# A change to a kernel

A Trainium2 kernel in Tile for eight cores. Each change is traced through the code before it is run; then its result is given, and at the end why.

## The inputs

From the reference program:

~~~python
kernel_name = 'mk_seq_postln_d1_jaxref_r4_790da4'
~~~

The reference program's inputs, by name, type and shape, before any split over the cores:

~~~text
L0_attn_x: bfloat16 [2, 2048, 256]
L0_attn_norm_w: bfloat16 [256]
L0_attn_norm_b: bfloat16 [256]
L0_attn_in_proj_w: bfloat16 [1024, 256]
L0_attn_conv_w: bfloat16 [512, 1, 4]
L0_attn_conv_b: bfloat16 [512]
L0_attn_x_proj_w: bfloat16 [33, 512]
L0_attn_dt_w: bfloat16 [512, 1]
L0_attn_dt_b: bfloat16 [512]
L0_attn_A_log: bfloat16 [512, 16]
L0_attn_D_skip: bfloat16 [512]
L0_attn_out_proj_w: bfloat16 [256, 512]
L0_ffn_router_w: bfloat16 [256, 8]
L0_ffn_router_b: bfloat16 [8]
L0_ffn_w1: bfloat16 [8, 256, 1024]
L0_ffn_b1: bfloat16 [8, 1024]
L0_ffn_w2: bfloat16 [8, 1024, 256]
L0_ffn_b2: bfloat16 [8, 256]
~~~

## The kernel

This version passes the check below.

~~~python
import numpy as np
import ml_dtypes
from concourse import mybir
import concourse.bass as bass
F = mybir.dt.float32
B = mybir.dt.bfloat16
A = mybir.ActivationFunctionType
O = mybir.AluOpType
ALL = [list(range(8))]
NP = 4
T = 128
CAP = 640
NE = 8
def input_shard_spec():
    return {}
def _consts():
    ident = np.eye(128, dtype=np.float32)
    tri = np.triu(np.ones((128, 128), np.float32))
    red = np.zeros((128, 256), np.float32)
    for dd in range(8):
        red[dd * 16:dd * 16 + 16, 120 + dd] = 1
    ind = np.zeros((128, 4, 128), np.float32)
    for q in range(4):
        ind[q, q, :] = 1
    ones = np.ones((128, 128), np.float32)
    one32 = np.zeros((128, 128), np.float32)
    one32[32] = 1
    c = np.concatenate([ident, 2 * ident, tri, ones, red, ind.reshape(128, -1), one32], 1)
    return c.astype(ml_dtypes.bfloat16)
def _percore():
    t = np.zeros((8, 128, 160), np.float32)
    for r in range(8):
        t[r, :, 0] = 1.0 if r > 0 else 0.0
        for q in range(r):
            t[r, q, 32:160] = 1.0
    return t.astype(ml_dtypes.bfloat16)
def kernel(tc, ins, outs):
    nc = tc.nc
    v, s, g, pe = nc.vector, nc.scalar, nc.gpsimd, nc.tensor
    I = {k[3:] if k.startswith("L0_") else k: a[tuple(slice(None) for _ in a.shape)] for k, a in ins.items()}
    pid = nc.sync.partition_id()
    cdram = nc.inline_tensor(_consts(), name="ctab")
    pdram = nc.inline_tensor(_percore(), name="ptab")
    from contextlib import ExitStack
    with ExitStack() as st:
        cp = st.enter_context(tc.sbuf_pool(name="const", bufs=1))
        wk = st.enter_context(tc.sbuf_pool(name="work", bufs=2))
        sc = st.enter_context(tc.sbuf_pool(name="scan", bufs=3))
        pc3 = st.enter_context(tc.sbuf_pool(name="piece", bufs=4))
        tp = st.enter_context(tc.sbuf_pool(name="tmp", bufs=1))
        ps_gen = st.enter_context(tc.psum_pool(name="psg", bufs=6))
        ps_y = st.enter_context(tc.psum_pool(name="psy", bufs=1))
        ps_o = st.enter_context(tc.psum_pool(name="pso", bufs=1))
        with tc.manual_schedule(engines={mybir.EngineType.Activation}):
            _body(tc, nc, I, outs, pid, cdram, pdram, cp, wk, sc, pc3, tp, ps_gen, ps_y, ps_o)
def _body(tc, nc, I, outs, pid, cdram, pdram, cp, wk, sc, pc3, tp, ps_gen, ps_y, ps_o):
    v, s, g, pe = nc.vector, nc.scalar, nc.gpsimd, nc.tensor
    def setE():
        s.preload_act_table_set("natural_log_exp_and_others")
    def setG():
        s.preload_act_table_set("gelu_and_others")
    setE()
    xf = I["attn_x"].flatten_outer_dims()
    xv = xf.rearrange("(p r t) d -> p r t d", p=NP, r=8)
    ct = cp.tile([128, 4 * 128 + 256 + 512 + 128], B, name="ct")
    ident, ident2, tri, ones = (ct[:, k * 128:(k + 1) * 128] for k in range(4))
    red = ct[:, 512:768]
    ind = ct[:, 768:1280].rearrange("p (q c) -> p q c", q=4)
    one32 = ct[:, 1280:1408]
    x_sb = cp.tile([128, NP, 256], B, name="x_sb")
    xh_sb = cp.tile([NP * 3, 256], B, name="xh_sb")
    vb = cp.tile([128, 16], B, name="vb")
    cw_b = cp.tile([128, 4, 4], B, name="cw_b")
    cbr = cp.tile([1, 512], B, name="cbr")
    dtr = cp.tile([1, 2, 512], B, name="dtr")
    al_b = cp.tile([128, 4, 2], B, name="al_b")
    pt = cp.tile([128, 160], B, name="pt")
    wi_n = wk.tile([128, 8, 256], B, name="wi_n", tag="oa", bufs=1)
    xw_n = wk.tile([33, 512], B, name="xw_n", tag="dl")
    wo_n = [wk.tile([128, 4, 128], B, name="wo_n", tag="hs", bufs=6) for _ in range(2)]
    wiv = I["attn_in_proj_w"].rearrange("(a p) d -> p a d", p=128)
    nc.scalar.dma_start(ct[:, :128], cdram[:, :128])
    nc.scalar.dma_start(wi_n[:, :4], wiv[:, :4])
    nc.sync.dma_start(x_sb[:, 0, :], xv[0, bass.ds(pid, 1), :, :].rearrange("o t d -> t (o d)"))
    nc.scalar.dma_start(vb[:, 0:2], I["attn_norm_w"].rearrange("(k p) -> p k", p=128))
    nc.scalar.dma_start(vb[:, 2:4], I["attn_norm_b"].rearrange("(k p) -> p k", p=128))
    nc.scalar.dma_start(cw_b[:], I["attn_conv_w"].rearrange("(a p) o k -> p a (o k)", p=128))
    prev = (pid + 7) % 8
    nc.sync.dma_start(xh_sb[0:3, :], xv[0, bass.ds(prev, 1), 125:128, :].rearrange("o t d -> (o t) d"))
    for p in range(1, NP):
        nc.sync.dma_start(xh_sb[3 * p:3 * p + 3, :], xf[bass.ds(pid * 128 + (p * 1024 - 3), 3), :])
    nc.sync.dma_start(x_sb[:, 1:, :], xv[1:, bass.ds(pid, 1), :, :].rearrange("p o t d -> t (p o) d"))
    nc.sync.dma_start(pt[:], pdram[bass.ds(pid, 1), :, :].rearrange("o p c -> p (o c)"))
    nc.scalar.dma_start(ct[:, 128:512], cdram[:, 128:512])
    nc.scalar.dma_start(wi_n[:, 4:], wiv[:, 4:])
    nc.scalar.dma_start(cbr[:], I["attn_conv_b"].rearrange("(o c) -> o c", o=1))
    nc.scalar.dma_start(xw_n[:], I["attn_x_proj_w"])
    g.dma_start(dtr[:, 0, :], I["attn_dt_w"].rearrange("c o -> o c"))
    g.dma_start(dtr[:, 1, :], I["attn_dt_b"].rearrange("(o c) -> o c", o=1))
    g.dma_start(vb[:, 4:8], I["attn_D_skip"].rearrange("(k p) -> p k", p=128))
    al = I["attn_A_log"].rearrange("(a s b d) n -> s (d n) a b", a=4, s=8, b=2)
    for b in range(2):
        nc.sync.dma_start(al_b[:, :, b], al[bass.ds(pid, 1), :, :, b].rearrange("o p a -> p (o a)"))
    g.dma_start(ct[:, 512:], cdram[:, 512:])
    for b in range(2):
        g.dma_start(wo_n[b][:], I["attn_out_proj_w"][b * 128:(b + 1) * 128, :].rearrange("p (a c) -> p a c", a=4))
    rw = cp.tile([128, 2, NE], B, name="rw")
    g.dma_start(rw[:], I["ffn_router_w"].rearrange("(k p) e -> p k e", p=128))
    rb = cp.tile([1, NE], B, name="rb")
    g.dma_start(rb[:], I["ffn_router_b"].rearrange("(o e) -> o e", o=1))
    bb = cp.tile([128, 2048], B, name="bb")
    g.memset(bb[:], 0.0)
    b1 = bb[:].rearrange("q (e h m) -> q e h m", e=NE, h=2)
    b2 = bb[:].rearrange("q (e d) -> q e d", e=NE)
    g.dma_start(b1[0:4], I["ffn_b1"].rearrange("e (h q m) -> q e h m", h=2, q=4))
    g.dma_start(b2[32:33], I["ffn_b2"].rearrange("(o e) d -> o e d", o=1))
    w1 = cp.tile([128, NE, 2, 1024], B, name="w1")
    w2 = cp.tile([128, NE, 8, 256], B, name="w2")
    pmask = pt[:, 0:1]
    ltsel = pt[:8, 32:160]
    def load_weights(c):
        e, w = 2 * (c % 4), c // 4
        if w == 0:
            nc.scalar.dma_start(w1[:, e:e + 2].rearrange("p e k h -> p (e k) h"),
                                I["ffn_w1"][e:e + 2].rearrange("e (k p) h -> p (e k) h", p=128))
        else:
            nc.scalar.dma_start(w2[:, e:e + 2].rearrange("p e q d -> p (e q) d"),
                                I["ffn_w2"][e:e + 2].rearrange("e (q p) d -> p (e q) d", p=128))
    for c in range(2):
        load_weights(c)
    eps = cp.tile([128, 1], F, name="eps")
    v.memset(eps[:], 1e-5)
    def tr_ps(shape):
        return ps_gen.tile(shape, B, name="g")
    def layer_stats(dst, src, P):
        st6 = wk.tile([P, 6], F, name="st6")
        v.bn_stats(st6[:], src)
        v.bn_aggr(dst, st6[:])
    mv = cp.tile([128, NP + 1, 2], F, name="mv")
    rs = cp.tile([128, NP + 1], F, name="rs")
    v.memset(mv[:], 1.0)
    layer_stats(mv[:, 0, :], x_sb[:, 0, :], 128)
    layer_stats(mv[:NP * 3, NP, :], xh_sb[:], NP * 3)
    s.activation(rs[:, 0:1], mv[:, 0, 1:2], A.Ln, bias=eps[:])
    s.activation(rs[:, 0:1], rs[:, 0:1], A.Exp, scale=-0.5)
    for p in range(1, NP):
        layer_stats(mv[:, p, :], x_sb[:, p, :], 128)
    s.activation(rs[:, 1:], mv[:, 1:, 1], A.Ln, bias=eps[:])
    s.activation(rs[:, 1:], rs[:, 1:], A.Exp, scale=-0.5)
    vf = cp.tile([128, 4], F, name="vf")
    v.tensor_copy(vf[:], vb[:, 0:4])
    nw, nb = vf[:, 0:2], vf[:, 2:4]
    xnh = cp.tile([NP * 3, 256], B, name="xnh")
    hT = cp.tile([128, 2, NP * 3], B, name="hT")
    def halo():
        v.tensor_scalar(xnh[:], xh_sb[:], mv[:NP * 3, NP, 0:1], rs[:NP * 3, NP:NP + 1], O.subtract, O.mult)
        ph = tr_ps([128, 2, 16])
        for k in range(2):
            pe.transpose(ph[:, k, :NP * 3], xnh[:, k * 128:(k + 1) * 128], ident[:NP * 3, :NP * 3])
        for k in range(2):
            v.tensor_scalar(hT[:, k, :], ph[:, k, :NP * 3], nw[:, k:k + 1], nb[:, k:k + 1], O.mult, O.add)
        for p in (0, 2):
            v.tensor_tensor(hT[:, :, 3 * p:3 * p + 3], hT[:, :, 3 * p:3 * p + 3], pmask[:, :, None].broadcast_to([128, 2, 3]), O.mult)
    PIECE = [dict() for _ in range(NP)]
    def preA(p):
        d = PIECE[p]
        xn = wk.tile([128, 256], B, name="xn")
        v.tensor_scalar(xn[:], x_sb[:, p, :], mv[:, p, 0:1], rs[:, p:p + 1], O.subtract, O.mult)
        pw = tr_ps([128, 2, 128])
        for k in range(2):
            pe.transpose(pw[:, k, :], xn[:, k * 128:(k + 1) * 128], ident)
        xT = wk.tile([128, 2, 131], B, name="xT")
        for k in range(2):
            s.activation(xT[:, k, 3:131], pw[:, k, :], A.Identity, bias=nb[:, k:k + 1], scale=nw[:, k:k + 1])
        yield
        v.tensor_copy(xT[:, :, 0:3], hT[:, :, 3 * p:3 * p + 3])
        xi = wk.tile([128, 4, 131], B, name="xi")
        for a2 in range(2):
            pi = ps_gen.tile([128, 2, 131], F, name="g")
            for b in range(2):
                a = 2 * a2 + b
                for k in range(2):
                    pe.matmul(pi[:, b], wiT[:, k, a * 128:(a + 1) * 128], xT[:, k], start=(b == 0 and k == 0), stop=(b == 1 and k == 1))
            s.activation(xi[:, 2 * a2:2 * a2 + 2], pi[:], A.Copy)
        yield
        pcv = ps_gen.tile([128, 4, 128], F, name="g")
        for a in range(4):
            for k in range(4):
                pe.matmul(pcv[:, a], diag[:, 4 * a + k, :], xi[:, a, k:k + 128], start=(a == 0 and k == 0), stop=False)
            pe.matmul(pcv[:, a], cbr[:, a * 128:(a + 1) * 128], ones[0:1, :], start=False, stop=a == 3)
        th = wk.tile([128, 4, 128], B, name="th")
        s.activation(th[:], pcv[:], A.Tanh)
        xc = wk.tile([128, 4, 128], B, name="xc")
        v.scalar_tensor_tensor(xc[:], th[:], 1.0, pcv[:], O.add, O.mult)
        yield
        pz = ps_gen.tile([128, 4, 128], F, name="g")
        for a in range(4):
            for k in range(2):
                pe.matmul(pz[:, a], wiT[:, k, 512 + a * 128:512 + (a + 1) * 128], xT[:, k, 3:131], start=(a == 0 and k == 0), stop=(a == 3 and k == 1))
        thz = wk.tile([128, 4, 128], B, name="thz", tag="th")
        s.activation(thz[:], pz[:], A.Tanh)
        sz = pc3.tile([128, 4, 128], B, name="sz")
        v.scalar_tensor_tensor(sz[:], thz[:], 1.0, pz[:], O.add, O.mult)
        yield
        px0 = ps_gen.tile([1, 128], F, name="g")
        for a in range(4):
            pe.matmul(px0[:], xwT[:, a, 0:1], xc[:, a], start=a == 0, stop=a == 3)
        xr = wk.tile([1, 128], B, name="xr")
        v.tensor_copy(xr[:], px0[:])
        bc = wk.tile([128, 2, 128], B, name="bc")
        pb = ps_gen.tile([128, 2, 128], F, name="g")
        for w in range(2):
            for a in range(4):
                pe.matmul(pb[:, w], wx[:, a, w, :], xc[:, a], start=(w == 0 and a == 0), stop=(w == 1 and a == 3))
        v.tensor_copy(bc[:], pb[:])
        d.update(xc=xc, xr=xr, bc=bc, sz=sz)
    early = [preA(0), preA(1)]
    setG()
    next(early[0])
    halo()
    next(early[1])
    wiT = cp.tile([128, 2, 1024], B, name="wiT")
    for hh in range(2):
        for k in range(2):
            pw = tr_ps([128, 4, 128])
            for a in range(4):
                pe.transpose(pw[:, a, :], wi_n[:, hh * 4 + a, k * 128:(k + 1) * 128], ident)
            v.tensor_scalar(wiT[:, k, hh * 512:(hh + 1) * 512], pw[:].rearrange("p a c -> p (a c)"), 1.0 if hh == 0 else 0.5, None, O.mult)
    v.tensor_scalar(cw_b[:], cw_b[:], 0.5, None, O.mult)
    diag = cp.tile([128, 16, 128], B, name="diag")
    v.tensor_tensor(diag[:], ident[:, None, :].broadcast_to([128, 16, 128]),
                    cw_b[:].rearrange("p a k -> p (a k)")[:, :, None].broadcast_to([128, 16, 128]), O.mult)
    v.tensor_scalar(cbr[:], cbr[:], 0.5, None, O.mult)
    xwT = cp.tile([128, 4, 33], B, name="xwT")
    px = tr_ps([128, 4, 64])
    for a in range(4):
        pe.transpose(px[:, a, :33], xw_n[:, a * 128:(a + 1) * 128], ident[:33, :33])
    v.tensor_copy(xwT[:], px[:, :, :33])
    wx = cp.tile([128, 4, 2, 128], B, name="wx")
    for q in range(2):
        for a in range(4):
            g.tensor_copy(wx[:, a, q, :].rearrange("p (d n) -> p d n", d=8),
                          xwT[:, a, None, 1 + 16 * q:17 + 16 * q].broadcast_to([128, 8, 16]))
    An = cp.tile([128, 8], F, name="An")
    woT = cp.tile([128, 4, 256], B, name="woT")
    def late_prep():
        s.activation(An[:], al_b[:].rearrange("p a b -> p (a b)"), A.Exp)
        v.tensor_scalar(An[:], An[:], -1.0, None, O.mult)
        for b in range(2):
            pw = tr_ps([128, 4, 128])
            for a in range(4):
                pe.transpose(pw[:, a, :], wo_n[b][:, a, :], ident)
            v.tensor_copy(woT[:, :, b * 128:(b + 1) * 128], pw[:])
    def preB(p):
        d = PIECE[p]
        xc, xr, bc = d["xc"], d["xr"], d["bc"]
        pv = ps_gen.tile([128, 4, 128], F, name="g")
        for a in range(4):
            pe.matmul(pv[:, a], dtr[:, 0, a * 128:(a + 1) * 128], xr[:], start=a == 0, stop=False)
            pe.matmul(pv[:, a], dtr[:, 1, a * 128:(a + 1) * 128], ones[0:1, :], start=False, stop=a == 3)
        ex = wk.tile([128, 4, 128], F, name="ex", bufs=1)
        s.activation(ex[:], pv[:], A.Abs)
        s.activation(ex[:], ex[:], A.Exp, scale=-1.0)
        s.activation(ex[:], ex[:], A.Ln, bias=1.0)
        dl = wk.tile([128, 4, 128], B, name="dl")
        v.scalar_tensor_tensor(dl[:], pv[:], 0.0, ex[:], O.max, O.add)
        dxs = wk.tile([128, 4, 128], B, name="dxs")
        v.tensor_tensor(dxs[:], dl[:], xc[:], O.mult)
        bca = pc3.tile([128, 8, 2, 128], B, name="bca", bufs=3)
        dla = pc3.tile([64, 8, 128], B, name="dla", bufs=2)
        dxa = pc3.tile([64, 8, 128], B, name="dxa", bufs=2)
        with tc.collective(replica_groups=ALL, shared_outs=[bca[:], dla[:], dxa[:]], sems=3) as cc:
            i0 = cc.remote_dma_broadcast_einops(bca[:].rearrange("p r q t -> p r (q t)"), bc[:].rearrange("p q t -> p (q t)"),
                                                remote_sem=cc.sems[0], repeat="R p f -> S p R f")
            pat = dict(rearrange="R (S j) a f -> S (a j) R f", sizes={"S": 8, "j": 16})
            i1 = cc.remote_dma_broadcast_einops(dla[:], dl[:], remote_sem=cc.sems[1], **pat)
            i2 = cc.remote_dma_broadcast_einops(dxa[:], dxs[:], remote_sem=cc.sems[2], **pat)
            cc.wait_inc(cc.sems[0], i0, acquire=[bca[:]])
            cc.wait_inc(cc.sems[1], i1, acquire=[dla[:]])
            cc.wait_inc(cc.sems[2], i2, acquire=[dxa[:]])
        xcD = pc3.tile([128, 4, 128], B, name="xcD")
        g.tensor_tensor(xcD[:], xc[:], vb[:, 4:8, None].broadcast_to([128, 4, 128]), O.mult)
        d.update(bca=bca, dla=dla, dxa=dxa, xcD=xcD)
    WL = [(0, 3), (0, 5), (0, 7), (1, 1), (1, 4), (1, 7)]
    def scanE(p):
        d = PIECE[p]
        d["da"], d["b"] = [], []
        for i in range(8):
            dx = sc.tile([128, 8, 128], B, name="dx")
            nc.sync.dma_start(dx[:].rearrange("p r t -> p (r t)"),
                              d["dxa"][8 * i:8 * i + 8].rearrange("p r t -> p (r t)")[:, None].broadcast_to([8, 16, 1024]))
            da = sc.tile([128, 1024], B, name="da", bufs=9)
            nc.sync.dma_start(da[:], d["dla"][8 * i:8 * i + 8].rearrange("p r t -> p (r t)")[:, None].broadcast_to([8, 16, 1024]))
            s.activation(da[:], da[:], A.Exp, scale=An[:, i:i + 1])
            if (p, i) in WL:
                load_weights(2 + WL.index((p, i)))
            b = sc.tile([128, 1024], B, name="b")
            eng = g if i % 8 != 7 else v
            eng.tensor_tensor(b[:].rearrange("p (r t) -> p r t", r=8), dx[:], d["bca"][:, :, 0, :], O.mult)
            d["da"].append(da)
            d["b"].append(b)
    hlast = [None] * 8
    def scanD(p):
        d = PIECE[p]
        py = ps_y.tile([128, 8, 64], F, name="py")
        for i in range(8):
            h_ = sc.tile([128, 1024], B, name="h", bufs=2)
            v.tensor_tensor_scan(h_[:], d["da"][i][:], d["b"][i][:], 0.0 if p % 2 == 0 else hlast[i], O.mult, O.add)
            if p % 2 == 0:
                hlast[i] = cp.tile([128, 1], F, name=f"hl{p}_{i}")[:]
                g.tensor_copy(hlast[i], h_[:, 1023:1024])
            hc = sc.tile([128, 8, 128], B, name="hc", bufs=2)
            v.tensor_tensor(hc[:], h_[:].rearrange("p (r t) -> p r t", r=8), d["bca"][:, :, 1, :], O.mult)
            for h in range(2):
                pe.matmul(py[:], red[:, 120 - 8 * i - 64 * h:248 - 8 * i - 64 * h], hc[:, :, 64 * h:64 * h + 64], start=(i == 0 and h == 0), stop=(i == 7 and h == 1))
        d["py"] = py
    cnts = []
    def post1(p):
        d = PIECE[p]
        ysb = wk.tile([128, 8, 64], B, name="ysb", bufs=1)
        v.tensor_copy(ysb[:], d["py"][:])
        ya = wk.tile([128, 8, 64], B, name="ya", bufs=1)
        with tc.collective(replica_groups=ALL, shared_outs=[ya[:]], sems=1) as cc:
            (r0,) = cc.sems
            inc = cc.remote_dma_broadcast_einops(
                ya[:], ysb[:], remote_sem=r0, rearrange="R (c j) S t -> S (R j) c t", sizes={"j": 16})
            cc.wait_inc(r0, inc, acquire=[ya[:]])
        gt = wk.tile([128, 4, 128], B, name="gt")
        for h in range(2):
            v.tensor_tensor(gt[:, :, 64 * h:64 * h + 64], ya[:, 4 * h:4 * h + 4, :], d["xcD"][:, :, 64 * h:64 * h + 64], O.add)
        v.tensor_tensor(gt[:], gt[:], d["sz"][:], O.mult)
        pa = ps_gen.tile([128, 256], F, name="g")
        for a in range(4):
            pe.matmul(pa[:], gt[:, a, :], woT[:, a, :], start=a == 0, stop=False)
        pe.matmul(pa[:], ident2, x_sb[:, p, :], start=False, stop=True)
        mvp = wk.tile([128, 2], F, name="mvp")
        layer_stats(mvp[:], pa[:], 128)
        r1 = wk.tile([128, 1], F, name="r1")
        s.activation(r1[:], mvp[:, 1:2], A.Ln, bias=eps[:])
        s.activation(r1[:], r1[:], A.Exp, scale=-0.5)
        x1 = wk.tile([128, 256], B, name="x1")
        v.tensor_scalar(x1[:], pa[:], mvp[:, 0:1], r1[:], O.subtract, O.mult)
        pw = tr_ps([128, 2, 128])
        for k in range(2):
            pe.transpose(pw[:, k, :], x1[:, k * 128:(k + 1) * 128], ident)
        x1T = wk.tile([128, 2, 128], B, name="x1T")
        v.tensor_copy(x1T[:], pw[:])
        pl_ = ps_gen.tile([128, NE], F, name="g")
        for k in range(2):
            pe.matmul(pl_[:], x1T[:, k, :], rw[:, k, :], start=k == 0, stop=False)
        pe.matmul(pl_[:], ones[0:1, :], rb[:], start=False, stop=True)
        lg = wk.tile([128, NE], F, name="lg")
        v.tensor_copy(lg[:], pl_[:])
        m8 = wk.tile([128, 8], F, name="m8")
        v.max(m8[:], lg[:])
        mk = wk.tile([128, NE], B, name="mk")
        v.tensor_scalar(mk[:], lg[:], m8[:, 1:2], None, O.is_ge)
        pcn = ps_gen.tile([1, NE], F, name="g")
        pe.matmul(pcn[:], ones[:, 0:1], mk[:], start=True, stop=True)
        cn = wk.tile([1, NE], B, name="cn")
        v.tensor_copy(cn[:], pcn[:])
        ca = cp.tile([8, NE], B, name=f"ca{p}")
        with tc.collective(replica_groups=ALL, shared_outs=[ca[:]], sems=1) as cc:
            (r0,) = cc.sems
            inc = cc.remote_dma_broadcast_einops(ca[:], cn[:], remote_sem=r0, repeat="R o e -> S (R o) e")
            cc.wait_inc(r0, inc, acquire=[ca[:]])
        cnts.append(ca)
        d.update(x1=x1, x1T=x1T, m8=m8, lg=lg, mk=mk, ca=ca)
    def post2(p):
        d = PIECE[p]
        m8, lg, mk, ca = d["m8"], d["lg"], d["mk"], d["ca"]
        nm = wk.tile([128, 1], F, name="nm")
        v.tensor_scalar(nm[:], m8[:, 0:1], -1.0, None, O.mult)
        sm = wk.tile([128, 1], F, name="sm")
        ge = wk.tile([128, NE], F, name="ge")
        s.activation(ge[:], lg[:], A.Exp, bias=nm[:], accum_out=sm[:])
        rc = wk.tile([128, 1], F, name="rc")
        v.reciprocal(rc[:], sm[:])
        gm = wk.tile([128, NE], F, name="gm")
        v.scalar_tensor_tensor(gm[:], ge[:], rc[:], mk[:], O.mult, O.mult)
        pp = ps_gen.tile([128, NE], F, name="g")
        pe.matmul(pp[:], tri, mk[:], start=True, stop=False)
        pe.matmul(pp[:], ltsel, ca[:], start=False, stop=p == 0)
        for q in range(p):
            pe.matmul(pp[:], ones[:8, :], cnts[q][:], start=False, stop=q == p - 1)
        w = wk.tile([128, NE], F, name="w")
        v.scalar_tensor_tensor(w[:], pp[:], CAP + 0.5, gm[:], O.is_lt, O.mult)
        d.update(w=w)
    def moeG(p):
        d = PIECE[p]
        d["hs"] = []
        for e in range(NE):
            for h in range(2):
                phh = ps_gen.tile([128, 4, 128], F, name="g")
                for q in range(4):
                    for k in range(2):
                        c = (h * 4 + q) * 128
                        pe.matmul(phh[:, q, :], w1[:, e, k, c:c + 128], d["x1T"][:, k, :], start=(q == 0 and k == 0), stop=False)
                pe.matmul(phh[:], b1[:, e, h, :], ind, start=False, stop=True)
                hs = wk.tile([128, 4, 128], B, name="hs", bufs=6)
                s.activation(hs[:], phh[:], A.Gelu)
                d["hs"].append(hs)
    def moeE(p):
        d = PIECE[p]
        acc = wk.tile([128, 256], F, name="acc")
        for e in range(NE):
            po = ps_o.tile([128, 256], F, name="po")
            for h in range(2):
                for q in range(4):
                    pe.matmul(po[:], d["hs"][2 * e + h][:, q, :], w2[:, e, h * 4 + q, :], start=(h == 0 and q == 0), stop=False)
            pe.matmul(po[:], one32, b2[:, e, :], start=False, stop=True)
            v.scalar_tensor_tensor(acc[:], po[:], d["w"][:, e:e + 1], d["x1"][:] if e == 0 else acc[:], O.mult, O.add)
        mv2 = wk.tile([128, 2], F, name="mv2")
        layer_stats(mv2[:], acc[:], 128)
        r2 = wk.tile([128, 1], F, name="r2")
        s.activation(r2[:], mv2[:, 1:2], A.Ln, bias=eps[:])
        s.activation(r2[:], r2[:], A.Exp, scale=-0.5)
        ot = wk.tile([128, 256], B, name="ot")
        v.tensor_scalar(ot[:], acc[:], mv2[:, 0:1], r2[:], O.subtract, O.mult)
        oa = wk.tile([128, 8, 256], B, name="oa", bufs=1)
        with tc.collective(replica_groups=ALL, shared_outs=[oa[:]], sems=1) as cc:
            (r0,) = cc.sems
            inc = cc.remote_dma_broadcast_einops(oa[:], ot[:], remote_sem=r0, repeat="R p f -> S p R f")
            cc.wait_inc(r0, inc, acquire=[oa[:]])
        of = outs[0][:, :, :].flatten_outer_dims().rearrange("(p r t) d -> p t r d", p=NP, r=8)
        nc.sync.dma_start(of[p], oa[:])
    def lock(*gens):
        gens = list(gens)
        while gens:
            gens = [q for q in gens if next(q, 0) is None]
    lock(*early)
    setE()
    preB(0)
    preB(1)
    late_prep()
    scanE(0)
    scanD(0)
    setG()
    lock(preA(2))
    setE()
    preB(2)
    scanE(1)
    for p in range(NP):
        post1(p)
        post2(p)
        if p + 1 < NP:
            scanD(p + 1)
        setG()
        if p == 0:
            lock(preA(3))
        moeG(p)
        setE()
        if p == 0:
            preB(3)
        if p + 2 < NP:
            scanE(p + 2)
        moeE(p)
~~~

## The check

Each version is built for the chip and then run in the instruction-level simulator with its race detector on. The run must end, and the outputs must be finite and agree with the reference within bounds. A version can fail by a data race, a semaphore race, a deadlock, NaN or inf, wrong values, a read of memory that it has not written, or a refusal by the build. The simulator fills memory that was never written with NaN and refuses most reads of bytes that still belong to an earlier tile. Tile gives a tile its slot at its first write; tiles of one tag take their slots in the order in which the code first writes them, while other ready work may be reordered; a deadlock over slots is found when the kernel is built.

## Change 1, to the kernel above

~~~diff
--- before.py
+++ after.py
@@ -76,8 +76,8 @@
     al_b = cp.tile([128, 4, 2], B, name="al_b")
     pt = cp.tile([128, 160], B, name="pt")
     wi_n = wk.tile([128, 8, 256], B, name="wi_n", tag="oa", bufs=1)
-    xw_n = wk.tile([33, 512], B, name="xw_n", tag="dl")
-    wo_n = [wk.tile([128, 4, 128], B, name="wo_n", tag="hs", bufs=6) for _ in range(2)]
+    xw_n = wk.tile([33, 512], B, name="xw_n", tag="k1", bufs=10)
+    wo_n = [wk.tile([128, 4, 128], B, name="wo_n", tag="k1", bufs=10) for _ in range(2)]
     wiv = I["attn_in_proj_w"].rearrange("(a p) d -> p a d", p=128)
     nc.scalar.dma_start(ct[:, :128], cdram[:, :128])
     nc.scalar.dma_start(wi_n[:, :4], wiv[:, :4])
@@ -115,7 +115,10 @@
     g.dma_start(b1[0:4], I["ffn_b1"].rearrange("e (h q m) -> q e h m", h=2, q=4))
     g.dma_start(b2[32:33], I["ffn_b2"].rearrange("(o e) d -> o e d", o=1))
     w1 = cp.tile([128, NE, 2, 1024], B, name="w1")
-    w2 = cp.tile([128, NE, 8, 256], B, name="w2")
+    pre_w = cp.tile([128, 4096], B, name="pre_w", tag="w2_3")
+    wiT = pre_w[:, :2048].rearrange("p (k c) -> p k c", k=2)
+    diag = pre_w[:, 2048:].rearrange("p (a c) -> p a c", a=16)
+    w2 = []
     pmask = pt[:, 0:1]
     ltsel = pt[:8, 32:160]
     def load_weights(c):
@@ -124,8 +127,9 @@
             nc.scalar.dma_start(w1[:, e:e + 2].rearrange("p e k h -> p (e k) h"),
                                 I["ffn_w1"][e:e + 2].rearrange("e (k p) h -> p (e k) h", p=128))
         else:
-            nc.scalar.dma_start(w2[:, e:e + 2].rearrange("p e q d -> p (e q) d"),
-                                I["ffn_w2"][e:e + 2].rearrange("e (q p) d -> p (e q) d", p=128))
+            t = cp.tile([128, 16, 256], B, name=f"w2_{e // 2}")
+            w2.append(t)
+            nc.scalar.dma_start(t[:], I["ffn_w2"][e:e + 2].rearrange("e (q p) d -> p (e q) d", p=128))
     for c in range(2):
         load_weights(c)
     eps = cp.tile([128, 1], F, name="eps")
@@ -188,16 +192,16 @@
             for k in range(4):
                 pe.matmul(pcv[:, a], diag[:, 4 * a + k, :], xi[:, a, k:k + 128], start=(a == 0 and k == 0), stop=False)
             pe.matmul(pcv[:, a], cbr[:, a * 128:(a + 1) * 128], ones[0:1, :], start=False, stop=a == 3)
-        th = wk.tile([128, 4, 128], B, name="th")
+        th = wk.tile([128, 4, 128], B, name="th", tag="k1", bufs=10)
         s.activation(th[:], pcv[:], A.Tanh)
-        xc = wk.tile([128, 4, 128], B, name="xc")
+        xc = wk.tile([128, 4, 128], B, name="xc", tag="k1", bufs=10)
         v.scalar_tensor_tensor(xc[:], th[:], 1.0, pcv[:], O.add, O.mult)
         yield
         pz = ps_gen.tile([128, 4, 128], F, name="g")
         for a in range(4):
             for k in range(2):
                 pe.matmul(pz[:, a], wiT[:, k, 512 + a * 128:512 + (a + 1) * 128], xT[:, k, 3:131], start=(a == 0 and k == 0), stop=(a == 3 and k == 1))
-        thz = wk.tile([128, 4, 128], B, name="thz", tag="th")
+        thz = wk.tile([128, 4, 128], B, name="thz", tag="k1", bufs=10)
         s.activation(thz[:], pz[:], A.Tanh)
         sz = pc3.tile([128, 4, 128], B, name="sz")
         v.scalar_tensor_tensor(sz[:], thz[:], 1.0, pz[:], O.add, O.mult)
@@ -205,9 +209,9 @@
         px0 = ps_gen.tile([1, 128], F, name="g")
         for a in range(4):
             pe.matmul(px0[:], xwT[:, a, 0:1], xc[:, a], start=a == 0, stop=a == 3)
-        xr = wk.tile([1, 128], B, name="xr")
+        xr = wk.tile([1, 128], B, name="xr", bufs=4)
         v.tensor_copy(xr[:], px0[:])
-        bc = wk.tile([128, 2, 128], B, name="bc")
+        bc = wk.tile([128, 2, 128], B, name="bc", bufs=4)
         pb = ps_gen.tile([128, 2, 128], F, name="g")
         for w in range(2):
             for a in range(4):
@@ -218,8 +222,8 @@
     setG()
     next(early[0])
     halo()
-    next(early[1])
-    wiT = cp.tile([128, 2, 1024], B, name="wiT")
+    for q in early[1:]:
+        next(q)
     for hh in range(2):
         for k in range(2):
             pw = tr_ps([128, 4, 128])
@@ -227,8 +231,7 @@
                 pe.transpose(pw[:, a, :], wi_n[:, hh * 4 + a, k * 128:(k + 1) * 128], ident)
             v.tensor_scalar(wiT[:, k, hh * 512:(hh + 1) * 512], pw[:].rearrange("p a c -> p (a c)"), 1.0 if hh == 0 else 0.5, None, O.mult)
     v.tensor_scalar(cw_b[:], cw_b[:], 0.5, None, O.mult)
-    diag = cp.tile([128, 16, 128], B, name="diag")
-    v.tensor_tensor(diag[:], ident[:, None, :].broadcast_to([128, 16, 128]),
+    v.tensor_tensor(diag, ident[:, None, :].broadcast_to([128, 16, 128]),
                     cw_b[:].rearrange("p a k -> p (a k)")[:, :, None].broadcast_to([128, 16, 128]), O.mult)
     v.tensor_scalar(cbr[:], cbr[:], 0.5, None, O.mult)
     xwT = cp.tile([128, 4, 33], B, name="xwT")
@@ -262,13 +265,13 @@
         s.activation(ex[:], pv[:], A.Abs)
         s.activation(ex[:], ex[:], A.Exp, scale=-1.0)
         s.activation(ex[:], ex[:], A.Ln, bias=1.0)
-        dl = wk.tile([128, 4, 128], B, name="dl")
+        dl = wk.tile([128, 4, 128], B, name="dl", tag="k1", bufs=10)
         v.scalar_tensor_tensor(dl[:], pv[:], 0.0, ex[:], O.max, O.add)
-        dxs = wk.tile([128, 4, 128], B, name="dxs")
+        dxs = wk.tile([128, 4, 128], B, name="dxs", tag="k1", bufs=10)
         v.tensor_tensor(dxs[:], dl[:], xc[:], O.mult)
-        bca = pc3.tile([128, 8, 2, 128], B, name="bca", bufs=3)
-        dla = pc3.tile([64, 8, 128], B, name="dla", bufs=2)
-        dxa = pc3.tile([64, 8, 128], B, name="dxa", bufs=2)
+        bca = pc3.tile([128, 8, 2, 128], B, name="bca")
+        dla = pc3.tile([64, 8, 128], B, name="dla")
+        dxa = pc3.tile([64, 8, 128], B, name="dxa")
         with tc.collective(replica_groups=ALL, shared_outs=[bca[:], dla[:], dxa[:]], sems=3) as cc:
             i0 = cc.remote_dma_broadcast_einops(bca[:].rearrange("p r q t -> p r (q t)"), bc[:].rearrange("p q t -> p (q t)"),
                                                 remote_sem=cc.sems[0], repeat="R p f -> S p R f")
@@ -279,7 +282,7 @@
             cc.wait_inc(cc.sems[1], i1, acquire=[dla[:]])
             cc.wait_inc(cc.sems[2], i2, acquire=[dxa[:]])
         xcD = pc3.tile([128, 4, 128], B, name="xcD")
-        g.tensor_tensor(xcD[:], xc[:], vb[:, 4:8, None].broadcast_to([128, 4, 128]), O.mult)
+        v.tensor_tensor(xcD[:], xc[:], vb[:, 4:8, None].broadcast_to([128, 4, 128]), O.mult)
         d.update(bca=bca, dla=dla, dxa=dxa, xcD=xcD)
     WL = [(0, 3), (0, 5), (0, 7), (1, 1), (1, 4), (1, 7)]
     def scanE(p):
@@ -289,7 +292,7 @@
             dx = sc.tile([128, 8, 128], B, name="dx")
             nc.sync.dma_start(dx[:].rearrange("p r t -> p (r t)"),
                               d["dxa"][8 * i:8 * i + 8].rearrange("p r t -> p (r t)")[:, None].broadcast_to([8, 16, 1024]))
-            da = sc.tile([128, 1024], B, name="da", bufs=9)
+            da = sc.tile([128, 1024], B, name="da", bufs=8)
             nc.sync.dma_start(da[:], d["dla"][8 * i:8 * i + 8].rearrange("p r t -> p (r t)")[:, None].broadcast_to([8, 16, 1024]))
             s.activation(da[:], da[:], A.Exp, scale=An[:, i:i + 1])
             if (p, i) in WL:
@@ -325,7 +328,7 @@
             inc = cc.remote_dma_broadcast_einops(
                 ya[:], ysb[:], remote_sem=r0, rearrange="R (c j) S t -> S (R j) c t", sizes={"j": 16})
             cc.wait_inc(r0, inc, acquire=[ya[:]])
-        gt = wk.tile([128, 4, 128], B, name="gt")
+        gt = wk.tile([128, 4, 128], B, name="gt", bufs=1)
         for h in range(2):
             v.tensor_tensor(gt[:, :, 64 * h:64 * h + 64], ya[:, 4 * h:4 * h + 4, :], d["xcD"][:, :, 64 * h:64 * h + 64], O.add)
         v.tensor_tensor(gt[:], gt[:], d["sz"][:], O.mult)
@@ -397,17 +400,17 @@
                         c = (h * 4 + q) * 128
                         pe.matmul(phh[:, q, :], w1[:, e, k, c:c + 128], d["x1T"][:, k, :], start=(q == 0 and k == 0), stop=False)
                 pe.matmul(phh[:], b1[:, e, h, :], ind, start=False, stop=True)
-                hs = wk.tile([128, 4, 128], B, name="hs", bufs=6)
+                hs = wk.tile([128, 4, 128], B, name="hs", tag="k1", bufs=10)
                 s.activation(hs[:], phh[:], A.Gelu)
                 d["hs"].append(hs)
     def moeE(p):
         d = PIECE[p]
-        acc = wk.tile([128, 256], F, name="acc")
+        acc = wk.tile([128, 256], F, name="acc", bufs=1)
         for e in range(NE):
             po = ps_o.tile([128, 256], F, name="po")
             for h in range(2):
                 for q in range(4):
-                    pe.matmul(po[:], d["hs"][2 * e + h][:, q, :], w2[:, e, h * 4 + q, :], start=(h == 0 and q == 0), stop=False)
+                    pe.matmul(po[:], d["hs"][2 * e + h][:, q, :], w2[e // 2][:, (e % 2) * 8 + h * 4 + q, :], start=(h == 0 and q == 0), stop=False)
             pe.matmul(po[:], one32, b2[:, e, :], start=False, stop=True)
             v.scalar_tensor_tensor(acc[:], po[:], d["w"][:, e:e + 1], d["x1"][:] if e == 0 else acc[:], O.mult, O.add)
         mv2 = wk.tile([128, 2], F, name="mv2")
@@ -429,16 +432,13 @@
         while gens:
             gens = [q for q in gens if next(q, 0) is None]
     lock(*early)
+    lock(preA(2), preA(3))
     setE()
-    preB(0)
-    preB(1)
+    for p in range(NP):
+        preB(p)
     late_prep()
     scanE(0)
     scanD(0)
-    setG()
-    lock(preA(2))
-    setE()
-    preB(2)
     scanE(1)
     for p in range(NP):
         post1(p)
@@ -446,12 +446,8 @@
         if p + 1 < NP:
             scanD(p + 1)
         setG()
-        if p == 0:
-            lock(preA(3))
         moeG(p)
         setE()
-        if p == 0:
-            preB(3)
         if p + 2 < NP:
             scanE(p + 2)
         moeE(p)
~~~

### Trace

1. Hunks in order.
 - `xw_n`, `wo_n`: moved to wk tag `k1`, 10 slots of 1024 B.
 - `w2` becomes a list. `pre_w` (cp, tag `w2_3`, 8192 B) holds the views `wiT` and `diag`.
 - `load_weights`: one tile `w2_{e//2}` per pair of experts.
 - `th`, `xc`, `thz`: moved to `k1`.
 - `xr`, `bc`: 4 slots.
 - `next` over `early[1:]`, and the old `wiT` tile goes; the old `diag` tile goes.
 - `dl`, `dxs`: `k1`. `bca`, `dla`, `dxa`: pool default of 4.
 - `xcD`: engine g becomes v.
 - `da`: 9 to 8. `gt`, `acc`: 1. `hs`: `k1`.
 - `moeE` indexes the `w2` list.
 - Driver: preA(2), preA(3) and all four preB calls run before the scans.

2. Who writes `wiT` and `diag` before they are read? `v.tensor_scalar(wiT[:, k, hh * 512:...])` covers k 0..1 and both halves, 2048 elements. `v.tensor_tensor(diag, ...)` covers 16 x 128 = 2048. Both come before `lock(*early)`, where the second and third segments read them. The first segment, run by `next`, reads neither. Slicing a tile before its first write already happens with `ct`.

3. Does `w2_3` collide with `pre_w`? Names act as default tags here: `ca{p}` and `hl{p}_{i}` are held live together in a pool of one buffer, which works only if each name has its own slot. So `w2_0..2` are separate and `w2_3` shares with `pre_w`, both 8192 B. The load for c = 7 is at `(1, 7)` in scanE(1). The last readers of `pre_w` are the PE matmuls `pcv` and `pz` of preA(3), now in `lock(preA(2), preA(3))`, earlier in the code. In the old driver preA(3) ran after scanE(1); the move is what makes the share possible. Tile's release depends on all accessors, so the DMA waits for those matmuls. The ACT queue carrying that DMA holds no later instruction that preA(3) needs.

4. List order and indices. WL gives c = 2..7: c = 2, 3 load w1 pairs e = 4, 6; c = 4, 5, 6, 7 append pairs 0, 1, 2, 3. All four are present before moeE(0). The index `(e % 2) * 8 + h * 4 + q`: e = 0 starts at 0, e = 5 at 8 in tile 2, e = 7 ends at 8+4+3 = 15. The source `p (e q) d` is ordered alike.

5. Can `k1` deadlock? First-write order: xw_n, wo0, wo1, then th0, xc0, th1, xc1, thz0, thz1, th2, xc2, th3, xc3, thz2, thz3, then dl0, dxs0 ... dl3, dxs3, then hs. Long-lived ones: wo0 and wo1 until late_prep, and xc0..3 until `xcD` in their preB. That is 6, leaving 4 free slots. xw_n is released at the `xwT` transposes; th and thz at their v instruction. At th3 the live set is at most wo0, wo1, xc0, xc1, xc2 plus dying temporaries thz0, thz1, th2, none of which needs a later `k1` tile.

6. A strict modulo rotation would put th3 (index 11) on wo0's slot, freed only by late_prep. The allocator described takes slots from a free pool, so th3 may take that of th0. Under it, no wait on wo0 arises.

7. preB run: each dl/dxs pair is freed when its sends finish. The receiving buffers bca, dla, dxa have 4 slots for 4 pieces, so no send waits for an old piece's scan. `bc` and `xr` have four slots, so all four can be produced before preB(0) finishes; `sz` and `xcD` have four from the pool. `ex` with one slot serialises: ex(p+1) waits for dl(p), earlier on v.

8. `hs` in moeG: 16 tiles in 10 slots. Gelu number 11 waits for po matmuls of e = 0 in moeE(p). Those need w2, hs 0 and 1, and `po`; the following v instruction needs `w` from post2(p), whose Exp precedes moeG on ACT. Six slots were enough for this pattern; ten loosen it.

9. `acc` with one slot: moeE(p+1) at e = 0 waits for `ot(p)`, which needs r2(p) on ACT. r2(p) precedes moeG(p+1) in ACT's manual order, so its gelus cannot block it. `gt` with one slot waits for pa(p-1) matmuls, which precede.

10. `da` with 8 slots: da(1, 7) waits for scan(0, 7). That scan needs b(0, 7), made by v, h slots freed by v and g, and hc slots freed by py matmuls; none needs ACT work after scanE(0). No cycle.

11. xT, xn and xi keep 2 slots. xT2 waits for pz0 and xi2 for pcv0, both done within the early lock. PSUM tag g is used in the new code order, each tile freed by v or ACT work close behind. No PSUM shape changes.

12. ACT tables: setG stays active through both locks (Identity, Copy, Tanh as before), then setE for preB, An and scanE. The removed setG/setE pair enclosed only the moved preA(2).

13. `xcD` on v: three bf16 SBUF operands starting at partition 0, legal. v reads xc with Tile's dependencies.

14. Space per partition: cp -8192; old tags dl, hs, th, xc, dxs -14336 against k1 +10240; xr +512; bc +1024; gt -1024; acc -1024; bca, dla, dxa +12288; da -2048. Net -2560 B, so it shrinks.

15. Semaphores: the same four 3-semaphore collectives, now issued back to back, each with its own `cc.sems`. How they are recycled is not printed; the number of collectives is the same.

16. Weighing: no fault found. The riskiest access is the w2_3 DMA over `wiT`/`diag`, closed by `lock(preA(2), preA(3))` preceding scanE(1) together with the tile release. The remaining doubt is slot assignment in `k1` while wo_n is held, where the free pool suffices. The forecast is a pass.

Verdict before the run: it passes the check (chance of passing: 84 in 100).

### Result

The version passed the check.

## Why change 1 passed

A near version deadlocked:

~~~text
concourse.bass_interp.DeadlockException: Deadlock detected!
Tile xT_230 (needed by I-314, InstTensorCopy from kernel.py::180) is waiting for a slot of tag 'xT' (without tag= or offset=, a tile's tag is its name) of pool 'work' (bufs=2); all of that tag's slots are held by xT_206, xT_222.
If the tiles on a line above must be live at the same time, raise bufs= for their tag or give some of them another tag.
Core 0, ins I-232, InstActivation from kernel.py::178 deadlocked waiting for instruction I-231, InstActivation from kernel.py::178 to start in instruction I-232
[cut]
~~~

From that version to this one:

~~~diff
--- before.py
+++ after.py
@@ -210,7 +210,7 @@
         for a in range(4):
             pe.matmul(px0[:], xwT[:, a, 0:1], xc[:, a], start=a == 0, stop=a == 3)
-        xr = wk.tile([1, 128], B, name="xr")
+        xr = wk.tile([1, 128], B, name="xr", bufs=4)
         v.tensor_copy(xr[:], px0[:])
-        bc = wk.tile([128, 2, 128], B, name="bc")
+        bc = wk.tile([128, 2, 128], B, name="bc", bufs=4)
         pb = ps_gen.tile([128, 2, 128], F, name="g")
         for w in range(2):
@@ -219,5 +219,5 @@
         v.tensor_copy(bc[:], pb[:])
         d.update(xc=xc, xr=xr, bc=bc, sz=sz)
-    early = [preA(q) for q in range(NP)]
+    early = [preA(0), preA(1)]
     setG()
     next(early[0])
@@ -433,4 +433,5 @@
             gens = [q for q in gens if next(q, 0) is None]
     lock(*early)
+    lock(preA(2), preA(3))
     setE()
     for p in range(NP):
~~~

The place that the near version broke is `xT`, which keeps two slots of tag `xT` while four pieces are now prepared early. Each first segment writes its own `xT`, and its last reader is the `pz` matmul three segments later. Here `early = [preA(0), preA(1)]` puts only two `xT` tiles in flight. `lock(*early)` emits their `pcv` and `pz` work before `lock(preA(2), preA(3))` asks for a third.

The near version built all four generators in `early`, so `next(early[0])` and the three turns of `for q in early[1:]` ran four first segments ahead of any second one. The message shows the result: `xT_230` waits while `xT_206` and `xT_222` hold both slots. Activation is under `tc.manual_schedule`, so the third piece's `xT` activations stand ahead of the first pieces' `xi` copies. Likely chain: `pcv` needs `xi`, and `pz` takes its `g` tile after `pcv`. Then the early `xT` tiles are never released, and I-232 stays behind I-231 on line 178.

The deciding rule comes from the message and the code: a tag's slots must free through work that does not sit behind the waiting instruction on an in-order engine.

On a chip. No chip run of this version is shown, and a pass in the simulator leaves that open.

The trace in hindsight. The forecast was right. Step 11 decided it: "xT2 waits for pz0 and xi2 for pcv0, both done within the early lock", the very tag that the near version's message names. The last step still ranked the `w2_3` load over `wiT` and `diag` as riskiest; step 3 closed that correctly. The space sum recounts to -2560 B, and th3 is indeed index 11. Step 2 leaves out the fourth segment, whose `pz` also reads `wiT`, after the same writes. Step 6 rested on the described free pool, and step 15 on unprinted semaphore recycling; the pass settles both doubts for this build and simulator run only. Whether `wo_n` under strict rotation would block is not run.

To carry over. When generator stages are started earlier, count the tiles of each tag that are first written before the oldest tile's last reader is emitted. On a manually ordered engine, check that no wait for a slot stands ahead of work that the release needs.
